# A change to a kernel

A Trainium2 kernel in raw Bass. Each change is traced through the code before it is run; then its result is given, and at the end why.

## The inputs

From the reference program:

~~~python
kernel_name = 'mk_decoder_postln_d1_seqx_r8_688a04'
~~~

The reference program's inputs, by name, type and shape:

~~~text
x: float32 [64, 64, 256]
ctx_2048: float32 [64, 64, 256]
L0_attn_qn_g: float32 [256]
L0_attn_qn_b: float32 [256]
L0_attn_kvn_g: float32 [256]
L0_attn_kvn_b: float32 [256]
L0_attn_Wq: float32 [256, 256]
L0_attn_bq: float32 [256]
L0_attn_Wkv: float32 [256, 512]
L0_attn_bkv: float32 [512]
L0_attn_Wo: float32 [256, 256]
L0_attn_bo: float32 [256]
L0_attn_ln_g: float32 [16]
L0_attn_ln_b: float32 [16]
L0_xattn_w_in: float32 [192, 64]
L0_xattn_b_in: float32 [192]
L0_xattn_w_out: float32 [64, 64]
L0_xattn_b_out: float32 [64]
L0_xattn_w_ct: float32 [64, 64]
L0_xattn_b_ct: float32 [64]
L0_ffn_w_gate_up: float32 [2048, 256]
L0_ffn_w_proj: float32 [256, 1024]
~~~

## The kernel

This version passes the check below. Parts that the changes do not touch are left out, as marked.

~~~python
from contextlib import ExitStack
import numpy as np
import concourse.bass as bass
import concourse.mybir as mybir
F32 = mybir.dt.float32
BF16 = mybir.dt.bfloat16
F16 = mybir.dt.float16
ALU = mybir.AluOpType
ACT = mybir.ActivationFunctionType
AX = mybir.AxisListType.X
NSEQ, SEQ, DIM = 64, 64, 256
ROWS = 128
TILES = NSEQ * SEQ // ROWS
AH, AD = 16, 16
XE, XT, XH, XD = 64, 256, 8, 8
BAND = 64
HID = 1024
# ... lines 18 to 24 stand in the diff
FILL = 9
UNROLL = 3
WCHUNKS = 6
WGROUPS = 1024 // GROUP
CONSTS = 19
class Tile:
    def __init__(self, base, count=None):
        self.base, self.count = base, count
        self.buf = base % UNROLL
        self.first = count is None and base == 0
    def number(self):
        return self.base if self.count is None else self.count * UNROLL + self.base
    def at(self, per_tile, k):
        if self.count is None:
            return self.base * per_tile + k
        return self.count * (UNROLL * per_tile) + (self.base * per_tile + k)
    def dma(self, transfers):
        turn = self.base // UNROLL + 1
# ... lines 43 to 45 left out
    def before(self, tiles=1):
        return Tile(self.base - tiles, self.count)
def steps(eng, step):
    def stages(base, count=None):
        tiles = []
        for lag in range(DEPTH):
            live = count is not None or 0 <= base - lag < TILES
            tiles.append(Tile(base - lag, count) if live else None)
        return tiles
    turns = (TILES - FILL - 1) // UNROLL
    for s in range(FILL):
        step(*stages(s))
    with eng.Fori(0, turns) as i:
        for u in range(UNROLL):
            step(*stages(FILL + u, i))
    for s in range(FILL + turns * UNROLL, TILES + DEPTH - 1):
        step(*stages(s))
def more(tile):
# ... lines 64 to 71 stand in the diff
def build(nc, t):
    ctx = ExitStack()
    with ctx:
        def sb(name, shape, dt=F32):
            return ctx.enter_context(nc.sbuf_tensor(name, shape, dt))
        def sem(name):
            return ctx.enter_context(nc.semaphore(name))
        def hold(eng, semaphore, value):
            eng.wait_ge(semaphore, value)
            if not isinstance(value, int):
                eng.sem_inc(s_passed, 1)
        ident = sb("ident", [128, 128])
        ident16 = sb("ident16", [128, 128], F16)
        identb = sb("identb", [128, 128], BF16)
        causal = sb("causal", [128, 8 * SEQ], BF16)
        cosT = sb("cosT", [128, AD])
        sinT = sb("sinT", [128, 2, AD // 2])
        lncol = sb("lncol", [128, 6])
# ... lines 90 to 136 left out
        q_rows = sb("q_rows", [128, 3, 4, XT], F16)
        k_rows = sb("k_rows", [128, 3, 4, XT], F16)
        v_pad = sb("v_pad", [128, 3, 2, UNITS, 32])
        rowmax = sb("rowmax", [128, 3, 128])
        negmax = sb("negmax", [32, 2, 128], F16)
        prob = sb("prob", [128, UNITS, 2, QW])
# ... lines 143 to 160 left out
        wraw = prob[:, :, :, :].rearrange("p a b c -> p (a b c)").rearrange("p (n c) -> p n c", n=WCHUNKS)
# ... lines 162 to 167 left out
        ps = ctx.enter_context(nc.psum_tensor("ps", [128, 8, 512], F32))
        MXB, STB, OTB, G5, G6, G7 = 0, 2, 4, 5, 6, 7
# ... lines 170 to 187 left out
        names = """a_chain a_mv a_eps a_pow x1_mv x1_eps x1_pow x2_mv x2_eps x2_pow y_mv y_eps y_pow inv_base rot_chain xn xnT_ps xnT
# ... lines 189 to 191 left out
                   st exp sel mx max maxT_ps maxhi maxlo
                   ot_ps ot tr_ps heads heads_c hf_ps hf z_ps zr gated ct_ps xres x2 x2_c
                   xs_hi xs xT_ps xT gate_ps gu_ps tanh hid hid_c sqsum inv hhi hlo hT_ps hT_a hT_v down_ps y3 yout y_c"""
        S = {n: sem("c_" + n) for n in names.split()}
        block = ctx.enter_context(nc.Block())
        @block.sync
        def _(sp):
            rows = lambda dram, tile: dram[bass.ds(tile.number() * ROWS, ROWS), :]
            def load_x(tile):
                sp.dma_start(xin[:, tile.buf, :], rows(t["x"], tile)).then_inc(s_x[tile.buf], 16)
# ... lines 202 to 226 left out
            def step(A, E, M, P, O, C, D):
                if A and more(A):
                    if M:
                        hold(sp, S["xbo"], M.at(1, 1))
                    load_x(A.before(-1))
                if P:
                    if D:
                        hold(sp, S["gated"], D.at(1, 1))
                    sp.dma_start(enc[:, P.buf, :], rows(t["ctx"], P)).then_inc(s_enc[P.buf], 16)
                if A:
                    hold(sp, S["qk"], A.at(2, 2))
                    if P:
                        hold(sp, S["o_ps"], P.at(1, 1))
                    b = A.buf
                    sp.dma_start(v_swap[64:128, b, :, :], v_own[0:64, b, :, :]).then_inc(s_vswap[b], 16)
                    sp.dma_start(v_swap[0:64, b, :, :], v_own[64:128, b, :, :]).then_inc(s_vswap[b], 16)
                if P:
                    hold(sp, S["maxhi"], P.at(1, 1))
                    hold(sp, S["maxlo"], P.at(1, 1))
                    for part in range(2):
                        sp.dma_start(q_rows[24 + part:128:32, P.buf, :, :],
                                     negmax[:, part, :]).then_inc(s_maxrow[P.buf], 16)
                if D:
                    hold(sp, S["yout"], D.at(1, 1))
                    sp.dma_start(rows(t["out"], D), yout[:, D.buf, :]).then_inc(s_out[D.buf], 16)
# ... lines 252 to 254 left out
        @block.tensor
        def _(pe):
            mm, tr = nc.tensor.matmul, nc.tensor.transpose
            pe.wait_ge(s_const, 16 * CONSTS)
            pe.wait_ge(s_setup, 1)
            for c in range(2):
                mm(ps[:, 0, 0:DIM], spread[:, c, :], wqkv[:, c, 0:DIM], start=c == 0, stop=c == 1)
            for c in range(2):
                last = mm(ps[:, 1, :], spread[:, 2 + c, :], wqkv[:, c, DIM:], start=c == 0, stop=c == 1)
            last.then_inc(s_setup, 1)
            def transpose_weights(n):
                pe.wait_ge(s_wq, n + 1)
                if n >= 2:
                    pe.wait_ge(s_wcopied, n - 1)
                for i in range(8):
                    col = (i % 4) * DIM + (i // 4) * 128 if n < 4 else 128 * i
                    last = tr(ps[:, 2 + n % 2, :].bitcast(BF16)[:, 128 * i:128 * i + 128],
                              wq16[:, n % 2, col:col + 128], identb[:, :])
# ... lines 273 to 302 stand in the diff
                if ng == 0 and not tile.first:
                    pe.wait_ge(S["ot"], tile.at(2, 0))
                if ng == 2:
                    pe.wait_ge(S["ot"], tile.at(2, 1))
                cols = (slice(0, QW), slice(64, 256))
                for kb in range(2):
                    for hq in range(4):
                        out = ps[32 * hq:32 * hq + 32, OTB, g * 256:(g + 1) * 256]
                        last = mm(out[:, cols[kb]], v_pad[:, tile.buf, kb, 4 * ng + hq, :], prob[:, 4 * ng + hq, kb, :],
                                  start=kb == 0, stop=kb == 1, skip_group_check=True, tile_position=(0, 32 * hq))
                if g == 1:
                    last.then_inc(S["ot_ps"], 1)
            def step(A, E, M, P, O, C, D):
                def bank_read(*readers):
                    for tile, name, per_tile, k in readers:
                        if tile:
                            return pe.wait_ge(S[name], tile.at(per_tile, k))
                def a_transpose():
                    pe.wait_ge(S["xn"], A.at(1, 1))
                    bank_read((C, "x2_c", 2, 1), (M, "pt", 2, 1), (E, "xnT", 1, 1))
# ... lines 323 to 325 left out
                def a_project_qk():
                    pe.wait_ge(S["xnT"], A.at(1, 1))
                    bank_read((M, "rows", 4, 3), (E, "qk", 2, 1))
                    for i in range(2):
                        last = mm(ps[:, G7, :], xnT[:, i, :], wqkv[:, i, 0:512], start=i == 0, stop=i == 1)
                    last.then_inc(S["qk_ps"], 1)
                def m_project_v():
                    bank_read((M, "rows", 4, 4))
                    for i in range(2):
                        last = mm(ps[:, G5, DIM + 128 * i:DIM + 128 * i + 128],
                                  x1[:, M.buf, 128 * i:128 * i + 128], wx_v[:, :], start=True, stop=True)
                    last.then_inc(S["vproj_ps"], 1)
                def a_project_v():
                    bank_read((M, "rows", 4, 4), (E, "qkT", 1, 1))
                    for i in range(2):
                        last = mm(ps[:, G5, 0:DIM], xnT[:, i, :], wqkv[:, i, 512:768], start=i == 0, stop=i == 1)
                    last.then_inc(S["v_ps"], 1)
                def e_transpose():
                    pe.wait_ge(S["qkn"], E.at(1, 1))
                    bank_read((D, "y3", 1, 1), (C, "hf", 1, 1), (O, "maxlo", 1, 1), (P, "vpad", 1, 1), (E, "qk", 2, 2))
# ... lines 346 to 348 left out
                def e_scores(r):
# ... lines 350 to 352 left out
                    else:
                        bank_read((A, "qk", 2, 1), (M, "rows", 4, 3))
                    mm(ps[:, G6 + r, :], identb[:, :], causal[:, :], start=True, stop=False, skip_group_check=True)
                    for f in range(2):
                        for b in range(2):
                            last = mm(
# ... lines 359 to 374 left out
                def e_values():
                    pe.wait_ge(S["pt"], E.at(2, 2))
                    hold(pe, s_vswap[E.buf], E.dma(2))
                    for half in range(2):
                        if half == 1:
                            hold(pe, S["o_even"], E.at(1, 1))
                        for slot in range(half, AH, 2):
                            h = slot_head(slot)
                            col = 17 * (AH // 2 * half + h // 2)
                            for b in range(2):
                                vals = v_own if b == half else v_swap
                                last = mm(ps[64 * b:64 * b + 64, G7, col:col + 17],
                                          probT_a[64 * half:64 * half + 64, slot // 2, 64 * b:64 * b + 64],
                                          vals[64 * half:64 * half + 64, E.buf, h, :], start=True, stop=True,
                                          tile_position=(64 * half, 64 * b))
                        last.then_inc(S["o_even" if half == 0 else "o_ps"], 1)
                def e_transpose_attn():
                    pe.wait_ge(S["attn"], E.at(1, 1))
                    for i in range(2):
                        last = tr(ps[:, G7, 128 * i:128 * i + 128], attn[:, 128 * i:128 * i + 128], ident[:, :])
                    last.then_inc(S["aT_ps"], 1)
                def e_output():
                    pe.wait_ge(S["aT"], E.at(1, 1))
                    for i in range(2):
                        last = mm(ps[:, G7, DIM:2 * DIM], attnT[:, i, :], wo[:, i, :], start=i == 0, stop=i == 1)
                    last.then_inc(S["wo_ps"], 1)
                def m_project(tile, part):
                    if part == 0:
                        pe.wait_ge(S["x1"], tile.at(1, 1))
                    elif part < 3:
                        pe.wait_ge(S["rows"], tile.at(4, part))
                    else:
                        bank_read((E, "qkT", 1, 1), (D, "y3", 1, 1), (C, "hf", 1, 1), (O, "maxlo", 1, 1), (P, "vpad", 1, 1))
                    for n in range(2):
                        last = mm(ps[:, G5 if part == 3 else G7, XT * n:XT * n + XT],
# ... lines 410 to 416 stand in the diff
                    pe.wait_ge(S["ot"], O.at(2, n + 1))
                    if n == 0:
                        bank_read((C, "hid", 2, 2), (P, "maxlo", 1, 1))
                    else:
                        bank_read((C, "hid", 2, 2), (E, "pt", 2, 1))
                    for i in range(4):
                        last = tr(ps[:, G5 + n, 128 * i:128 * i + 128],
                                  headsT[:, 2 * n + i // 2, 128 * (i % 2):128 * (i % 2) + 128], ident[:, :])
                    last.then_inc(S["tr_ps"], 1)
                def o_features():
                    pe.wait_ge(S["heads"], O.at(2, 2))
                    for i in range(2):
                        last = tr(ps[:, G5, 128 * i:128 * i + 128], heads[:, i, :], ident[:, :])
                    last.then_inc(S["hf_ps"], 1)
                def o_out():
                    pe.wait_ge(S["hf"], O.at(1, 1))
                    bank_read((C, "hT_a", 1, 1), (O, "heads", 2, 2))
                    mm(ps[:, G6, 0:256], wx_out[:, :], heads_f[:, :, :].rearrange("p a b -> p (a b)"),
                       start=True, stop=True).then_inc(S["z_ps"], 1)
                def c_ct():
                    pe.wait_ge(S["gated"], C.at(1, 1))
                    mm(ps[:, G6, 0:256], wx_ct[:, :], gated[:, :], start=True, stop=True).then_inc(S["ct_ps"], 1)
# ... lines 439 to 445 left out
                def c_gate_up(c):
                    gate, up = ((G7, G5), (G5, G6))[c]
                    if c == 0:
                        if C.first:
                            pe.wait_ge(s_wcopied, WCHUNKS)
                        pe.wait_ge(S["xT"], C.at(1, 1))
                        bank_read((E, "sub", 2, 2), (M, "rows", 4, 3), (D, "hid", 2, 1))
                    else:
                        pe.wait_ge(S["hid"], C.at(2, 1))
                    for b, base in ((gate, 0), (up, HID)):
                        if b == up and c == 0:
                            bank_read((P, "maxlo", 1, 1), (D, "y3", 1, 1))
                        if b == up and c == 1:
                            bank_read((E, "pt", 2, 1), (C, "xT", 1, 1))
                        for i in range(4):
                            last = mm(ps[:, b, :], xsplitT[:, i, :],
                                      wgu[:, i % 2, base + 512 * c:base + 512 * c + 512],
                                      start=i == 0, stop=i == 3)
                        last.then_inc(S["gate_ps" if b == gate else "gu_ps"], 1)
                def c_transpose_hidden(part):
                    if part == 0:
                        pe.wait_ge(S["hhi"], C.at(1, 1))
                        bank_read((O, "heads", 2, 2), (C, "hid", 2, 2))
                    else:
                        pe.wait_ge(S["hlo"], C.at(1, 1))
                        bank_read((O, "hf", 1, 1), (C, "hid", 2, 2))
                    for i in range(8):
                        last = tr(bank16(G6 - part)[:, 128 * i:128 * i + 128],
                                  hsplit[:, part, 128 * i:128 * i + 128], ident16[:, :])
                    last.then_inc(S["hT_ps"], 1)
                def c_down():
                    pe.wait_ge(S["hT_a"], C.at(1, 1))
                    pe.wait_ge(S["hT_v"], C.at(1, 1))
                    for i in range(16):
                        last = mm(ps[:, G5, 0:256], hT[:, i // 8, i % 8, :], wproj[:, i % 8, :],
# ... lines 481 to 492 stand in the diff
                        c_ct()
                    if k == 0 and M:
                        m_project(M, 2)
                    if k == 1 and A:
                        a_transpose()
                    if k == 1 and M:
                        m_project(M, 3)
                    if k == 2 and A:
                        a_project_qk()
                    if k == 2 and M:
                        m_project_v()
                    if k == 2 and A:
                        a_project_v()
                    if k == 3 and E:
                        e_scores(0)
                        e_scores(1)
                    if k == 4 and P:
# ... lines 510 to 521 left out
                        o_transpose(0)
                    if k == 10 and E:
                        e_transpose_attn()
                    if k == 11 and E:
                        e_output()
                    if k == 11 and O:
                        o_transpose(1)
                    if k == 12 and C:
                        c_transpose_hidden(0)
                    if k == 13 and O:
                        o_features()
                    if k == 14 and C:
                        c_transpose_hidden(1)
                    if k == 14 and O:
                        o_out()
                    if k == 14 and E:
                        m_project(E, 0)
                    if k == 15 and C:
# ... lines 540 to 548 stand in the diff
                        e_transpose_probs(0)
            steps(pe, step)
        @block.scalar
        def _(act):
            copy = nc.scalar.activation
            act.wait_ge(s_ready, 1)
            def weight_parts(n):
                act.wait_ge(s_wload[n], 16)
                if n >= 2:
                    act.wait_ge(s_wT, n - 1)
                if n >= 1:
                    act.wait_ge(s_wq, n)
# ... lines 561 to 569 stand in the diff
                    act.wait_ge(S["ot_ps"], O.at(2, n + 1))
                    copy(headsT[:, 2 * n:2 * n + 2, :].rearrange("p a b -> p (a b)"), ps[:, OTB, :],
                         ACT.Copy).then_inc(S["ot"], 1)
                def copy_probs(c):
                    act.wait_ge(S["pt_ps"], E.at(2, c + 1))
                    copy(probT_a[:, 4 * c:4 * c + 4, :].rearrange("p a b -> p (a b)"), ps[:, G6 + c, :],
                         ACT.Copy).then_inc(S["pt"], 1)
                for k in range(UNITS):
# ... lines 578 to 586 stand in the diff
                             bias=lncol[:, 1:2], scale=lncol[:, 0:1])
                        for e in range(4):
                            last = copy(kT[:, :, e, :], ps[:, G5, 256:512].rearrange("p (a b) -> p a b", a=2),
                                        ACT.Identity, bias=kgain[:, e, 1:2], scale=kgain[:, e, 0:1])
                        last.then_inc(S["qkT"], 1)
                    if k == 1 and A:
                        act.wait_ge(S["xnT_ps"], A.at(1, 1))
                        copy(xnT[:, :, :].rearrange("p a b -> p (a b)"), ps[:, G6, 0:256], ACT.Copy).then_inc(S["xnT"], 1)
                    if k == 2 and O:
                        copy_values(0)
                    if k == 2 and C:
                        act.wait_ge(S["x2"], C.at(1, 1))
                        copy(xsplit[:, 0, :], x2[:, C.buf, :], ACT.Copy).then_inc(S["xs_hi"], 1)
                    if k == 4 and P:
                        act.wait_ge(S["maxT_ps"], P.at(1, 1))
                        if O:
                            act.wait_ge(s_maxrow[O.buf], O.dma(2))
                        copy(negmax[:, 0, :], ps[0:32, G5, 0:128], ACT.Copy, scale=-1.0).then_inc(S["maxhi"], 1)
                    if k == 5 and C:
                        act.wait_ge(S["xT_ps"], C.at(1, 1))
                        copy(xsplitT[:, :, :].rearrange("p a b -> p (a b)"), bank16(G6)[:, 0:512],
                             ACT.Copy).then_inc(S["xT"], 1)
                    if k == 5 and E:
                        act.wait_ge(S["sub"], E.at(2, 2))
                        copy(prob_a[:, :], prob_a[:, :], ACT.Exp, scale=float(AD) ** -0.5).then_inc(S["expa"], 1)
                    if k == 6 and C:
                        act.wait_ge(S["gate_ps"], C.at(2, 1))
                        copy(th[:, 0, :], ps[:, G7, :], ACT.Tanh, scale=0.5).then_inc(S["tanh"], 1)
                    if k == 6 and E:
                        copy_probs(0)
                    if k == 6 and A:
                        act.wait_ge(S["sq_in"], A.at(1, 1))
                        copy(qk_sq[:, :], rot1[:, :], ACT.Square).then_inc(S["sq"], 1)
                    if k == 8 and E:
                        copy_probs(1)
                    if k == 8 and C:
                        act.wait_ge(S["gate_ps"], C.at(2, 2))
                        copy(th[:, 1, :], ps[:, G5, :], ACT.Tanh, scale=0.5).then_inc(S["tanh"], 1)
                    if k == 9 and C:
                        act.wait_ge(S["hid"], C.at(2, 2))
                        copy(sq_junk[:, :], hid[:, :], ACT.Square, accum_out=hss[:, 0:1]).then_inc(S["sqsum"], 1)
                    if k == 10 and E:
                        act.wait_ge(S["aT_ps"], E.at(1, 1))
                        copy(attnT[:, :, :].rearrange("p a b -> p (a b)"), ps[:, G7, 0:256], ACT.Copy).then_inc(S["aT"], 1)
                    if k == 10 and O:
                        copy_values(1)
                    if k == 11 and C:
                        act.wait_ge(S["inv"], C.at(1, 1))
                        copy(hsplit[:, 0, :], hid[:, :], ACT.Copy, scale=rstd_h).then_inc(S["hhi"], 1)
                    if k == 13 and C:
                        act.wait_ge(S["hT_ps"], C.at(2, 1))
                        copy(hT[:, 0, :, :].rearrange("p a b -> p (a b)"), bank16(G6), ACT.Copy).then_inc(S["hT_a"], 1)
                    if k == 14 and C:
                        act.wait_ge(S["hT_ps"], C.at(2, 2))
                        copy(hT[:, 1, :, :].rearrange("p a b -> p (a b)"), bank16(G5), ACT.Copy).then_inc(S["hT_v"], 1)
                    if k == 14 and O:
                        act.wait_ge(S["z_ps"], O.at(1, 1))
                        copy(zr[:, :], ps[:, G6, 0:256], ACT.Relu, bias=bx_col[:, 4:5]).then_inc(S["zr"], 1)
                    if k % 8 == 0 and quantises(A):
                        weight_parts(2 * A.base + k // 8)
            rstd_h = hss[:, 3:4]
            steps(act, step)
        @block.gpsimd
        def _(pool):
            g = nc.gpsimd
            g.memset(v_pad[:, :, :, :, :], 0.0).then_inc(s_pads, 1)
            g.memset(v_own[:, :, :, :], 1.0).then_inc(s_pads, 1)
            g.memset(rowmax[:, :, :], 0.0).then_inc(s_pads, 1)
            g.memset(minus_half[:, :], -0.5)
            g.memset(expo[:, 0:1], -0.5)
            g.memset(expo[:, 1:2], 0.5)
# ... lines 658 to 664 stand in the diff
                    g.affine_select(out=lead, in_=lead, compare_op=ALU.is_ge, fill=0.0,
                                    base=BAND - 64 * kb, pattern=[[0, 2], [1, cut]], channel_multiplier=-1)
                    last = g.affine_select(out=trail, in_=trail, compare_op=ALU.is_ge, fill=0.0,
                                           base=BAND + 64 * kb - cut, pattern=[[0, 2], [-1, QW - cut]],
                                           channel_multiplier=1)
                last.then_inc(S["sel"], 1)
            def power(slot, tile, ready, eps, done):
                hold(pool, S[ready], tile.at(1, 1))
                g.tensor_scalar(base[:, slot, 0:1], mv[:, slot, 1:2], EPS, None, ALU.add).then_inc(S[eps], 1)
                hold(pool, S[eps], tile.at(1, 1))
                g.tensor_tensor(rstd[:, slot, 0:1], base[:, slot, 0:1], expo[:, 0:1], ALU.pow).then_inc(S[done], 1)
            def power_a(tile):
                mean, var = mv[:, 0, 0:1], mv[:, 0, 1:2]
                hold(pool, S["a_mv"], tile.at(1, 1))
                g.tensor_scalar(base[:, 0, 0:1], var, EPS, None, ALU.add)
                g.tensor_tensor(rot[:, 0:1], mean, mean, ALU.mult).then_inc(S["a_eps"], 1)
                hold(pool, S["a_eps"], tile.at(3, 1))
                g.tensor_tensor(rot[:, 0:1], rot[:, 0:1], var, ALU.add).then_inc(S["a_eps"], 1)
                hold(pool, S["a_eps"], tile.at(3, 2))
                g.tensor_scalar(rot[:, 1:2], rot[:, 0:1], DIM / 4.0 / AD, None, ALU.mult)
                g.tensor_scalar(base[:, 0, 1:2], rot[:, 0:1], DIM / 4.0, None, ALU.mult).then_inc(S["a_eps"], 1)
                hold(pool, S["a_eps"], tile.at(3, 3))
                g.tensor_tensor(rstd[:, 0, 0:2], base[:, 0, 0:2], expo[:, 0:2], ALU.pow).then_inc(S["a_pow"], 1)
            def step(A, E, M, P, O, C, D):
                def rotary():
                    hold(pool, S["qk"], A.at(2, 1))
# ... lines 691 to 699 left out
                def rotary_power(part):
                    if part == 0:
                        hold(pool, S["qkrot"], A.at(1, 1))
                    h = slice(8 * part, 8 * part + 8)
# ... lines 704 to 706 left out
                def rotary_scale():
                    hold(pool, S["pool_r"], A.at(2, 1))
                    g.tensor_scalar(hsum[:, 1, :], hsum[:, 1, :], rstd[:, 0, 1:2], None, ALU.mult).then_inc(S["pool_r"], 1)
                    hold(pool, S["pool_r"], A.at(2, 2))
# ... lines 711 to 714 left out
                for k in range(UNITS):
                    if k == 1 and C:
                        power(2, C, "x2_mv", "x2_eps", "x2_pow")
                    if k == 4 and E:
                        g.tensor_tensor(xbo[:, :], xin[:, E.buf, :], bo[:, :], ALU.add).then_inc(S["xbo"], 1)
                    if k == 5 and D:
                        power(3, D, "y_mv", "y_eps", "y_pow")
                    if k == 6 and O:
                        if C:
                            hold(pool, S["x2_c"], C.at(2, 1))
                        g.tensor_scalar(xres[:, :], x1[:, O.buf, :], bx_col[:, 5:6], None, ALU.add).then_inc(S["xres"], 1)
                    if 8 <= k < 12 and A:
                        rotary_power(k - 8)
                    if k == 10 and C:
                        hold(pool, S["inv_base"], C.at(1, 1))
                        g.tensor_tensor(hss[:, 3:4], hss[:, 2:3], expo[:, 0:1], ALU.pow).then_inc(S["inv"], 1)
                    if k == 12 and E:
                        power(1, E, "x1_mv", "x1_eps", "x1_pow")
                    if k == 12 and A:
# ... lines 734 to 743 stand in the diff
                        hold(pool, S["xs_hi"], C.at(1, 1))
                        g.tensor_tensor(xsplit[:, 1, :], x2[:, C.buf, :], xsplit[:, 0, :], ALU.subtract).then_inc(S["xs"], 1)
                    if k == 15 and O:
                        hold(pool, S["zr"], O.at(1, 1))
                        hold(pool, s_enc[O.buf], O.dma(1))
                        g.tensor_tensor(gated[:, :], zr[:, :], enc[:, O.buf, :], ALU.mult).then_inc(S["gated"], 1)
            pool.wait_ge(s_ready, 1)
            power_a(Tile(0))
            steps(pool, step)
        @block.vector
        def _(dve):
            v = nc.vector
            class Chain:
                def __init__(self, name, tile, per_tile):
                    self.sem, self.tile, self.per_tile, self.k = S[name], tile, per_tile, 0
                def __call__(self, ins):
                    self.k += 1
                    ins.then_inc(self.sem, 1)
                    hold(dve, self.sem, self.tile.at(self.per_tile, self.k))
                def done(self):
                    assert self.k == self.per_tile
            def ln_stats(chain, slot, src):
                chain(v.bn_stats(stat[:, slot, 0:6], src))
                return v.bn_aggr(mv[:, slot, :], stat[:, slot, 0:6])
            def ln_apply(slot, src, dst):
                return v.tensor_scalar(dst, src, mv[:, slot, 0:1], rstd[:, slot, 0:1], ALU.subtract, ALU.mult)
# ... lines 770 to 793 left out
            def quantise(n, part):
                w16 = wq16[:, n % 2, :]
                if part == 1:
                    dve.wait_ge(s_wparts, n + 1)
                    link(v.tensor_reduce(wsum[:, :], g3(wtmp[:, 0, :]), AX, ALU.add))
                    link(v.tensor_scalar(wscale[:, :], wsum[:, :], 1.0 / GROUP, 1e-8, ALU.mult, ALU.max))
                    link(v.tensor_scalar(wcut[:, :], wscale[:, :], 257.0 / 512.0, None, ALU.mult))
                if part == 2:
                    link(v.tensor_tensor(g3(wtmp[:, 0, :]), g3(wtmp[:, 0, :]), over(wcut[:, :]), ALU.is_gt))
                    link(v.tensor_tensor(wtmp[:, 0, :], wtmp[:, 0, :], wtmp[:, 1, :], ALU.mult))
                if part == 3:
                    link(v.tensor_tensor(g3(wtmp[:, 0, :]), g3(wtmp[:, 0, :]), over(wscale[:, :]), ALU.mult))
                    link(v.tensor_tensor(wtmp[:, 0, :], wtmp[:, 0, :], w16, ALU.subtract))
                if part == 4:
                    v.tensor_tensor(w16, w16, wtmp[:, 0, :], ALU.add).then_inc(s_wq, 1)
                if part == 6:
                    dve.wait_ge(s_wT, n + 1)
                    src = ps[:, 2 + n % 2, :].bitcast(BF16)
                    if n < 4:
                        ins = v.tensor_copy(wgu[:, :, 512 * n:512 * n + 512], src.rearrange("p (c n) -> p c n", c=2))
# ... lines 814 to 824 stand in the diff
                dve.wait_ge(s_x[tile.buf], tile.dma(1))
                ln_stats(chain, 0, xin[:, tile.buf, :]).then_inc(S["a_mv"], 1)
                chain.done()
            def a_norm(tile):
                dve.wait_ge(S["a_pow"], tile.at(1, 1))
                ln_apply(0, xin[:, tile.buf, :], xn[:, :]).then_inc(S["xn"], 1)
            def step(A, E, M, P, O, C, D):
                def a_qk():
                    dve.wait_ge(S["qk_ps"], A.at(1, 1))
                    v.tensor_tensor(qk[:, :], ps[:, G7, :], qkv_bias[:, 0:512], ALU.add).then_inc(S["qk"], 1)
                    dve.wait_ge(S["v_ps"], A.at(1, 1))
                    if P:
                        dve.wait_ge(S["o_ps"], P.at(1, 1))
                    v.tensor_tensor(v_own[:, A.buf, :, 0:AD], ps[:, G5, 0:256].rearrange("p (h d) -> p h d", d=AD),
                                    qkv_bias[:, 512:768].rearrange("p (h d) -> p h d", d=AD),
                                    ALU.add).then_inc(S["qk"], 1)
                heads3 = lambda x: x.rearrange("p (h d) -> p h d", d=AD)
                def a_center():
# ... lines 843 to 855 left out
                def e_softmax():
                    scores3 = [ps[:, G6 + r, :].rearrange("p (h k) -> p h k", k=SEQ) for r in range(2)]
                    heads_of = [slice(AH // 2 * r, AH // 2 * r + AH // 2) for r in range(2)]
# ... lines 859 to 870 left out
                    v.reciprocal(arec3, o4[:, :, :, 16]).then_inc(S["attn_c"], 1)
                    dve.wait_ge(S["attn_c"], E.at(3, 3))
                    v.tensor_tensor(attn[:, :].rearrange("p (h a d) -> p a h d", a=2, d=AD), o4[:, :, :, 0:AD],
                                    arec3.unsqueeze(3).broadcast_to([128, 2, AH // 2, AD]), ALU.mult).then_inc(S["attn"], 1)
                def e_x1_stats():
                    chain = Chain("x1_c", E, 2)
                    dve.wait_ge(S["wo_ps"], E.at(1, 1))
                    dve.wait_ge(S["xbo"], E.at(1, 1))
                    chain(v.tensor_tensor(y1[:, :], ps[:, G7, DIM:2 * DIM], xbo[:, :], ALU.add))
                    ln_stats(chain, 1, y1[:, :]).then_inc(S["x1_mv"], 1)
                    chain.done()
                def e_x1():
                    dve.wait_ge(S["x1_pow"], E.at(1, 1))
                    if O:
                        dve.wait_ge(S["xres"], O.at(1, 1))
                    ln_apply(1, y1[:, :], x1[:, E.buf, :]).then_inc(S["x1"], 1)
                def m_rows(tile, part):
                    i, g = part // 2, part % 2
# ... lines 889 to 895 stand in the diff
                                    ALU.add, ALU.mult).then_inc(S["rows_c"], 1)
                    hold(dve, S["rows_c"], tile.at(4, part + 1))
                    v.scalar_tensor_tensor(rows[:, tile.buf, g:4:2, :], proj, bias,
                                           high[:, part % 2, :, :], ALU.add, ALU.subtract).then_inc(S["rows"], 1)
                def m_values():
                    dve.wait_ge(S["vproj_ps"], M.at(1, 1))
                    v.tensor_tensor(v_pad[:, M.buf, :, :, 0:XD],
                                    ps[:, G5, DIM:2 * DIM].rearrange("p (b u d) -> p b u d", b=2, d=XD),
                                    bx_v[:, :].rearrange("p (u d) -> p u d", d=XD).unsqueeze(1)
                                    .broadcast_to([128, 2, UNITS, XD]), ALU.add).then_inc(S["vpad"], 1)
                def p_low():
                    dve.wait_ge(S["maxhi"], P.at(1, 1))
                    v.scalar_tensor_tensor(negmax[:, 1, :], ps[0:32, G5, 0:128], -1.0, negmax[:, 0, :],
                                           ALU.mult, ALU.subtract).then_inc(S["maxlo"], 1)
                def o_heads(n):
                    dve.wait_ge(S["tr_ps"], O.at(2, n + 1))
                    blocks = ps[:, G5 + n, :].rearrange("p (g q h d) -> p g q h d", g=2, q=2, h=4)
                    rec = xrec[:, 16 * n:16 * n + 16].rearrange("p (g q h) -> p g q h", g=2, q=2)
# ... lines 914 to 929 left out
                def c_x2():
                    dve.wait_ge(S["x2_pow"], C.at(1, 1))
                    ln_apply(2, y2[:, :], x2[:, C.buf, :]).then_inc(S["x2"], 1)
# ... lines 933 to 942 left out
                def c_low(half):
                    if half == 0:
                        dve.wait_ge(S["hhi"], C.at(1, 1))
                    h = slice(HID // 2 * half, HID // 2 * half + HID // 2)
                    last = v.scalar_tensor_tensor(hsplit[:, 1, h], hid[:, h], hss[:, 3:4], hsplit[:, 0, h],
                                                  ALU.mult, ALU.subtract)
                    if half == 1:
                        last.then_inc(S["hlo"], 1)
                def d_residual(tile):
                    dve.wait_ge(S["down_ps"], tile.at(1, 1))
                    v.tensor_tensor(y3[:, :], ps[:, G5, 0:256], x2[:, tile.buf, :], ALU.add).then_inc(S["y3"], 1)
                def d_stats():
                    chain = Chain("y_c", D, 1)
                    hold(dve, S["y3"], D.at(1, 1))
                    ln_stats(chain, 3, y3[:, :]).then_inc(S["y_mv"], 1)
                    chain.done()
                def d_out():
                    if D.base >= 3 or D.count is not None:
                        b = D.before(3)
                        dve.wait_ge(s_out[b.buf], b.dma(1))
                    dve.wait_ge(S["y_pow"], D.at(1, 1))
# ... lines 964 to 972 stand in the diff
                        m_rows(M, 2)
                    if k == 1 and M:
                        m_rows(M, 3)
                    if k == 1 and C:
                        c_x2_stats(x2_chain)
                    if k == 2 and A:
                        a_qk()
                    if k == 2 and C:
                        c_x2()
                    if k == 2 and M:
                        m_values()
                    if k == 3 and E:
                        e_softmax()
                    if k == 4 and P:
                        p_low()
                    if k == 4 and D:
                        d_stats()
# ... lines 990 to 1090 left out
~~~

## The check

Each version is built for the chip and then run in the instruction-level simulator with its race detector on. The run must end, and the outputs must be finite and agree with the reference within bounds. A version can fail by a data race, a semaphore race, a deadlock, NaN or inf, wrong values, a read of memory that it has not written, or a refusal by the build. The simulator fills memory that was never written with NaN and refuses most reads of bytes that still belong to an earlier tile.

## Change 1, to the kernel above

~~~diff
--- before.py
+++ after.py
@@ -18,7 +18,8 @@
 GROUP = 64
 UNITS = 16
 QW = 192
-MX_LAG, ST_LAG, PV_LAG = 4, 7, 11
+PAIRS = UNITS // 2
+MX_SLOT, ST_SLOT, PV_SLOT = 4, 10, 14
 EPS = 1e-5
 RMS_EPS = float(np.finfo(np.float32).eps)
 DEPTH = 7
@@ -64,8 +65,15 @@
     return tile.count is not None or tile.base + 1 < TILES
 def quantises(tile):
     return tile and tile.count is None and tile.base < WCHUNKS // 2
-def unit_of(slot, lag, this, last):
-    return (this, slot - lag) if slot >= lag else (last, slot - lag + UNITS)
+def pair_of(slot, first, this, last):
+    if slot % 2:
+        return None, 0
+    return (this, (slot - first) // 2) if slot >= first else (last, (slot - first + UNITS) // 2)
+def group_of(slot, first, this, last):
+    n = (slot - first) % UNITS
+    if n % 4:
+        return None, 0
+    return (this, n // 4) if slot >= first else (last, n // 4)
 def slot_head(slot):
     r, f, e = slot // 8, slot // 4 % 2, slot % 4
     return 8 * f + 4 * r + e
@@ -273,30 +281,35 @@
                 last.then_inc(s_wT, 1)
             pe.wait_ge(s_ready, 1)
             pe.wait_ge(s_pads, 4)
-            def scores(tile, u):
-                ng, hq = u // 4, u % 4
-                q = slice(32 * hq, 32 * hq + 26)
-                if u == 0:
+            halves = (slice(0, 128), slice(0, QW)), (slice(128, 256), slice(64, 256))
+            def scores_ready(tile, p):
+                if p == 0:
                     pe.wait_ge(s_maxrow[tile.buf], tile.dma(2))
-                if not (tile.first and u < 2):
-                    pe.wait_ge(S["exp"], tile.at(UNITS, u - 1))
-                b = STB + u % 2
-                mm(ps[:, b, 0:QW], k_rows[q, tile.buf, ng, 0:128], q_rows[q, tile.buf, ng, 0:QW],
-                   start=True, stop=True)
-                mm(ps[:, b, QW:2 * QW], k_rows[q, tile.buf, ng, 128:256], q_rows[q, tile.buf, ng, 64:256],
-                   start=True, stop=True).then_inc(S["st"], 1)
-            def max_scores(tile, u):
-                ng, hq = u // 4, u % 4
-                q = slice(32 * hq, 32 * hq + 24)
-                if u == 0:
+                if not (tile.first and p == 0):
+                    pe.wait_ge(S["exp"], tile.at(PAIRS, p))
+            def max_ready(tile, p):
+                if p == 0:
                     pe.wait_ge(S["rows"], tile.at(4, 4))
-                if not (tile.first and u < 2):
-                    pe.wait_ge(S["max"], tile.at(UNITS, u - 1))
-                b = MXB + u % 2
-                mm(ps[:, b, 0:QW], q_rows[q, tile.buf, ng, 0:128], k_rows[q, tile.buf, ng, 0:QW],
-                   start=True, stop=True)
-                mm(ps[:, b, QW:2 * QW], q_rows[q, tile.buf, ng, 128:256], k_rows[q, tile.buf, ng, 64:256],
-                   start=True, stop=True).then_inc(S["mx"], 1)
+                if not (tile.first and p == 0):
+                    pe.wait_ge(S["max"], tile.at(PAIRS, p))
+            def scores(tile, p, half):
+                own, others = halves[half]
+                for j in range(2):
+                    ng, hq = (2 * p + j) // 4, (2 * p + j) % 4
+                    q = slice(32 * hq, 32 * hq + 26)
+                    last = mm(ps[:, STB + j, QW * half:QW * half + QW], k_rows[q, tile.buf, ng, own],
+                              q_rows[q, tile.buf, ng, others], start=True, stop=True)
+                if half == 1:
+                    last.then_inc(S["st"], 1)
+            def max_scores(tile, p, half):
+                own, others = halves[half]
+                for j in range(2):
+                    ng, hq = (2 * p + j) // 4, (2 * p + j) % 4
+                    q = slice(32 * hq, 32 * hq + 24)
+                    last = mm(ps[:, MXB + j, QW * half:QW * half + QW], q_rows[q, tile.buf, ng, own],
+                              k_rows[q, tile.buf, ng, others], start=True, stop=True)
+                if half == 1:
+                    last.then_inc(S["mx"], 1)
             def values(tile, ng):
                 g = ng % 2
                 pe.wait_ge(S["sel"], tile.at(UNITS // 2, 2 * ng + 2))
@@ -410,7 +423,7 @@
                                   wx_qk[:, part, n, :], x1[:, tile.buf, :], start=True, stop=True)
                     last.then_inc(S["proj_ps"], 1)
                 def p_transpose_max():
-                    pe.wait_ge(S["max"], P.at(UNITS, UNITS))
+                    pe.wait_ge(S["max"], P.at(PAIRS, PAIRS))
                     bank_read((M, "vpad", 1, 1), (D, "y3", 1, 1))
                     tr(ps[:, G5, 0:128], rowmax[:, P.buf, :], ident[:, :]).then_inc(S["maxT_ps"], 1)
                 def o_transpose(n):
@@ -481,12 +494,17 @@
                                   start=i == 0, stop=i == 15)
                     last.then_inc(S["down_ps"], 1)
                 for k in range(UNITS):
-                    tile, u = unit_of(k, ST_LAG, P, O)
-                    if tile:
-                        scores(tile, u)
-                    tile, u = unit_of(k, MX_LAG, M, P)
-                    if tile:
-                        max_scores(tile, u)
+                    st_tile, st_pair = pair_of(k, ST_SLOT, P, O)
+                    mx_tile, mx_pair = pair_of(k, MX_SLOT, M, P)
+                    if st_tile:
+                        scores_ready(st_tile, st_pair)
+                    if mx_tile:
+                        max_ready(mx_tile, mx_pair)
+                    for half in range(2):
+                        if st_tile:
+                            scores(st_tile, st_pair, half)
+                        if mx_tile:
+                            max_scores(mx_tile, mx_pair, half)
                     if k == 0 and E:
                         e_transpose()
                     if k == 0 and C:
@@ -540,9 +558,9 @@
                         c_down()
                     if k == 15 and E:
                         m_project(E, 1)
-                    tile, u = unit_of(k, PV_LAG, P, O)
-                    if tile and u % 4 == 3:
-                        values(tile, u // 4)
+                    tile, ng = group_of(k, PV_SLOT, P, O)
+                    if tile:
+                        values(tile, ng)
                     if k == 6 and C:
                         c_gate_up(0)
                     if k == 6 and E:
@@ -561,9 +579,9 @@
                 copy(wq16[:, n % 2, :], wraw[:, n, :], ACT.Copy)
                 copy(wtmp[:, 0, :], wraw[:, n, :], ACT.Abs)
                 copy(wtmp[:, 1, :], wraw[:, n, :], ACT.Sign).then_inc(s_wparts, 1)
-            def exp(tile, u):
-                act.wait_ge(S["st"], tile.at(UNITS, u + 1))
-                copy(prob[:, u, :, :].rearrange("p a b -> p (a b)"), ps[:, STB + u % 2, 0:2 * QW],
+            def exp(tile, p):
+                act.wait_ge(S["st"], tile.at(PAIRS, p + 1))
+                copy(prob[:, 2 * p:2 * p + 2, :, :].rearrange("p u a b -> p u (a b)"), ps[:, STB:STB + 2, 0:2 * QW],
                      ACT.Exp, scale=float(XD) ** -0.5).then_inc(S["exp"], 1)
             def step(A, E, M, P, O, C, D):
                 def copy_values(n):
@@ -578,9 +596,9 @@
                     if k == 13 and O:
                         act.wait_ge(S["hf_ps"], O.at(1, 1))
                         copy(heads_f[:, :, :].rearrange("p a b -> p (a b)"), ps[:, G5, 0:256], ACT.Copy).then_inc(S["hf"], 1)
-                    tile, u = unit_of(k, ST_LAG, P, O)
+                    tile, p = pair_of(k, ST_SLOT, P, O)
                     if tile:
-                        exp(tile, u)
+                        exp(tile, p)
                     if k == 0 and E:
                         act.wait_ge(S["qkT_ps"], E.at(1, 1))
                         copy(qT[:, :, :].rearrange("p a b -> p (a b)"), ps[:, G5, 0:256], ACT.Identity,
@@ -658,7 +676,7 @@
             pool.wait_ge(s_pads, 3)
             g.memset(v_pad[:, :, :, :, XD:XD + 1], 1.0).then_inc(s_pads, 1)
             def select(tile, chunk):
-                hold(pool, S["exp"], tile.at(UNITS, 2 * chunk + 2))
+                hold(pool, S["exp"], tile.at(PAIRS, chunk + 1))
                 u = slice(2 * chunk, 2 * chunk + 2)
                 for kb, cut in ((0, 64), (1, 128)):
                     lead, trail = prob[:, u, kb, 0:cut], prob[:, u, kb, cut:QW]
@@ -734,10 +752,9 @@
                         rotary_scale()
                     if k == 14 and A and more(A):
                         power_a(A.before(-1))
-                    if k % 2 == 0:
-                        tile, u = unit_of(k, ST_LAG + 1, P, O)
-                        if tile:
-                            select(tile, u // 2)
+                    tile, p = pair_of(k, ST_SLOT, P, O)
+                    if tile:
+                        select(tile, p)
                     if k == 2 and A:
                         rotary()
                     if k == 2 and C:
@@ -814,11 +831,12 @@
                     else:
                         ins = v.tensor_copy(wproj[:, :, 128 * (n - 4):128 * (n - 4) + 128], src.rearrange("p (c n) -> p c n", c=8))
                     ins.then_inc(s_wcopied, 1)
-            def unit_max(tile, u):
-                dve.wait_ge(S["mx"], tile.at(UNITS, u + 1))
-                ng, hq = u // 4, u % 4
-                v.tensor_reduce(rowmax[:, tile.buf, 8 * hq + 2 * ng:8 * hq + 2 * ng + 2],
-                                ps[:, MXB + u % 2, 0:2 * QW].rearrange("p (a b) -> p a b", a=2),
+            def pair_max(tile, p):
+                dve.wait_ge(S["mx"], tile.at(PAIRS, p + 1))
+                ng, hq = p // 2, 2 * (p % 2)
+                of_head = rowmax[:, tile.buf, 0:32].rearrange("p (h c) -> p h c", h=4)
+                v.tensor_reduce(of_head[:, hq:hq + 2, 2 * ng:2 * ng + 2],
+                                ps[:, MXB:MXB + 2, 0:2 * QW].rearrange("p j (a b) -> p j a b", a=2),
                                 AX, ALU.max).then_inc(S["max"], 1)
             def a_stats(tile):
                 chain = Chain("a_chain", tile, 1)
@@ -889,7 +907,7 @@
                     bank, rows = (G5 if part == 3 else G7), (q_rows, k_rows)[i]
                     dve.wait_ge(S["proj_ps"], tile.at(4, part + 1))
                     if part == 0 and O:
-                        dve.wait_ge(S["st"], O.at(UNITS, UNITS))
+                        dve.wait_ge(S["st"], O.at(PAIRS, PAIRS))
                     proj = ps[:, bank, :].rearrange("p (n t) -> p n t", n=2)
                     bias = bx_col[:, part:part + 1]
                     v.tensor_scalar(high[:, part % 2, :, :], proj, bias, bx_col[:, 6 + i:7 + i],
@@ -964,9 +982,9 @@
                     ln_apply(3, y3[:, :], yout[:, D.buf, :]).then_inc(S["yout"], 1)
                 x2_chain = rotary_chain = None
                 for k in range(UNITS):
-                    tile, u = unit_of(k, MX_LAG, M, P)
+                    tile, p = pair_of(k, MX_SLOT, M, P)
                     if tile:
-                        unit_max(tile, u)
+                        pair_max(tile, p)
                     if k == 0 and C:
                         x2_chain = c_x2_residual()
                     if k == 0 and M:
~~~

### Trace

1. The diff, hunk by hunk.
 - Constants: lags 4, 7, 11 become slots 4, 10, 14, and PAIRS = 8.
 - `pair_of` and `group_of` replace `unit_of`.
 - PE `scores` and `max_scores` work on pairs and halves, using banks 2,3 and 0,1, with one `st`/`mx` increment per pair.
 - `p_transpose_max` waits for PAIRS.
 - The PE slot loop hoists both readiness waits and interleaves the matmuls.
 - `values` is called through `group_of`.
 - ACT `exp` reads two banks and writes two units of `prob`.
 - Pool `select` has a new count and slot.
 - DVE `pair_max` reads banks 0,1 and writes four `rowmax` columns.
 - `m_rows` waits for `O.at(PAIRS, PAIRS)`.

2. Slot tables, by hand.
 - MX: k=4,6..14 give M pairs 0..5; k=0,2 give P pairs (0-4+16)//2=6 and 7.
 - ST: k=10,12,14 give P pairs 0,1,2; k=0,2,4,6,8 give O pairs 3..7. Odd slots give None.
 - Values: k=14 gives P group 0; k=2,6,10 give n=4,8,12, so O groups 1,2,3.
 - The old code had u=k-11 with u%4==3, giving the same four slots 14, 2, 6, 10. `copy_values(0)` at ACT k=2 and `copy_values(1)` at k=10 therefore keep their relation to bank OTB.

3. Do the counts agree? `st`, `mx`, `exp` and `max` each rise 8 times per tile. `exp` waits `tile.at(PAIRS, p + 1)` and `pair_max` the same. PE waits `tile.at(PAIRS, p)`: tile 0 p=1 waits 1, tile 1 p=0 waits 8, and tile 31 p=7 waits 255. In the loop, `at` gives count*24+base*8+k, which matches. `select` waits `chunk + 1`. `sel` already rose 8 times per tile, and `values` still waits 2*ng+2 under `UNITS // 2`.

4. Are two banks safe with one wait? PE writes banks 2 and 3 for pair p only after `exp` of pair p-1, which read both. Banks 0 and 1 are handled likewise through `max`. Tile 0 pair 0 has no earlier reader of this kind. Banks 2,3 previously held weight transposes. The first scores now come at s=3, k=10 instead of k=7 and 8, still behind `s_maxrow`, whose chain includes DVE `p_low` at k=4. The ordering toward weight copies is no weaker than before, though the schedule of quantise part 6 is left out.

5. Row tiles: pair p uses hq=0,1 or 2,3. Could two row tiles write one bank together, which the Trainium skill's PSUM page names as a collision? `ps[:, STB + j, ...]` gives bank 2 only row tile hq and bank 3 only hq+1, in both halves. MXB + j does the same. The next row tile on a bank sits behind `exp` or `max`. Within a pair, no bank mixes row tiles.

6. The increment is only on the last matmul (j=1, half=1). Does it cover the other three, two of them in another row group? The TensorE page says matmuls complete in program order even when tiles overlap, so it covers them. In half 1, `start=True` clears the bank's written bits but not its data, and nothing accumulates on half 0.

7. Operands.
 - `exp` input `ps[:, 2:4, 0:384]` is [128,2,384]; the output `prob[:, 2p:2p+2]` flattened is [128,2,384].
 - `pair_max` input is [128,2,2,192], reduced over X to [128,2,2].
 - Its output is `of_head[:, hq:hq+2, 2ng:2ng+2]`, columns 8*hq+2*ng. For p=3: ng=1, hq=2, columns 18,19,26,27. Old units 6 and 7 gave 8*2+2=18 and 8*3+2=26, the same.
 - ACT and DVE reads across PSUM banks by one instruction are allowed on TRN2. The fp32 `prob` output is in SBUF.

8. Matmul contents: `halves[0]` is own 0:128 with others 0:192; `halves[1]` is 128:256 with 64:256. These match the old k/q slices, with output columns 0:192 and 192:384.

9. Reuse of `prob`. At k=10 ACT writes units 0,1 of P while PE group 3 of O reads units 12..15: disjoint. Group 0 of the earlier tile was issued at the previous step's k=14, before the `st` that releases this exp, and PE had waited `sel` there, so Pool is done too. The alias `wraw` is read by ACT only for A.base<3, steps 0..2. The first exp is at s=3, behind its wait on `st`; PE's `transpose_weights` waited `s_wq` before that, which DVE raises after its wait on `s_wparts`.

10. Is `rows` overwritten too early? `m_rows` part 0 of tile E writes the buffer of O (three tiles back) after `S["st"]` reaches `O.at(8, 8)`. That comes at PE k=8, before `m_project(E, 0)` at k=14. For P, max pair 7 is at k=2 and `p_transpose_max` at k=4 waits all 8. Rows 24 and 25 arrive after maxhi and maxlo, and scores pair 0 at k=10 waits `s_maxrow` 2. `v_pad` of M shares a buffer with C, whose group 3 ended a step earlier; the `vproj_ps` wait orders it.

11. Deadlock: does a hoisted wait close a ring? At even slot k, old PE waited for exp and max of slot k-2; the new code waits for the same slots. At k=10 the previous exp is O pair 7 at k=8. Scores now additionally stand behind `max` of slot k-2, DVE's first act in that slot. No printed DVE work before it needs a later `st`.

12. `select` moved later against `values`.
 - Group 0 at k=14 now needs Pool k=12, behind `power(1, E, ...)`. PE already waits `x1` in `m_project(E, 0)` at k=14 before `values`, so that chain was already required.
 - Group 3 at k=10 needs Pool k=8, behind `rotary_power(0)` and its `qkrot` hold. The DVE slot that raises `qkrot` is left out. Its inputs are printed at A's k=2 projections and ACT k=6, all ahead of PE k=10.
 - Group 1 needs k=0 and group 2 needs k=4, behind `xs_hi` and `rotary`, both fed by slot 2.

13. Do odd slots lose cover? PE no longer waits on `exp` and `max` there. Printed G5..G7 writes have their own waits: `m_project` on `x1`, on `rows` or through `bank_read`, `o_transpose` through `bank_read`, `c_ct` on `gated`, `o_out` on `hf` and on `hT_a` or `heads`. In the odd slots none of them waits on `exp` or `max`. The hold count is unchanged at eight selects per tile.

14. Weighing: no fault follows from the printed lines. The riskiest access is two row tiles streaming together into banks 2,3 beside the two-bank exp read; `pe.wait_ge(S["exp"], tile.at(PAIRS, p))` and the bank index `STB + j` close it. The remaining doubt is the unprinted slot of `qkrot`, which could make a ring. The forecast is that the version passes.

Verdict before the run: it passes the check (chance of passing: 85 in 100).

### Result

The version passed the check. It also gave the right result on a Trainium2 chip.

## Why change 1 passed

A near version deadlocked:

~~~text
DeadlockException: Deadlock detected!
simulate(): machine quiescent with 43 timeline(s) still parked — deadlock:
  core 0 I-1071: parked on SemWait { wait: SyncWait { sync_type: semaphore, id: 177, ant_name: Some("c_rows"), wait_mode: sem_ge_imm, wait_value: Some(13), wait_reg: None }, receive_overhead_ns: 29 }
  core 0 I-117: parked on SemWait { wait: SyncWait { sync_type: semaphore, id: 151, ant_name: Some("c_qk"), wait_mode: sem_ge_imm, wait_value: Some(12), wait_reg: None }, receive_overhead_ns: 0 }
[cut]
~~~

From that version to this one:

~~~diff
--- before.py
+++ after.py
@@ -908,5 +908,5 @@
                     dve.wait_ge(S["proj_ps"], tile.at(4, part + 1))
                     if part == 0 and O:
-                        dve.wait_ge(S["st"], O.at(UNITS, UNITS))
+                        dve.wait_ge(S["st"], O.at(PAIRS, PAIRS))
                     proj = ps[:, bank, :].rearrange("p (n t) -> p n t", n=2)
                     bias = bx_col[:, part:part + 1]
~~~

The change makes `S["st"]` rise once per pair, 8 per tile, so each reader of that count must be rescaled. The easiest to miss is on the Vector queue: `dve.wait_ge(S["st"], O.at(PAIRS, PAIRS))` in `m_rows`, which protects the `q_rows` and `k_rows` buffer shared by E and O.

At step 4, O is tile 0 and the wait asks for 8. PE issues tile 0's pair 7 at k=8, then P's pairs at k=10, 12 and 14, so 11 increments are available before `m_project(E, 1)` at k=15.

The near version differs only in that line, `O.at(UNITS, UNITS)`, which asks for 16. Without it `rows` is not raised for E, tile 3. The message shows a wait on `c_rows` for 13. That equals `tile.at(4, 1)` for tile 3, likely PE in `m_project(E, 1)`. PE is in order, so `st` stays at 11. The wait on `c_qk` for 12 equals `A.at(2, 2)` for tile 5, likely the sync queue one step further on. The instruction ids are not mapped in print.

The rule comes from the code: a threshold must use the producer's increments per tile. The chip result is a separate run that was right.

The trace in hindsight. The forecast was right. Step 10 decided it: `S["st"]` reaches `O.at(8, 8)` at PE k=8, before `m_project(E, 0)` at k=14. Step 3 supplied the eight increments per tile.

Step 12 is false for one group: "Group 1 needs k=0 and group 2 needs k=4, behind `xs_hi` and `rotary`". The select at Pool k=0 is issued before slot 2, and the k=2 select is issued ahead of both `rotary` and the `xs_hi` hold in that slot, so of the selects at k=0, 2 and 4 only group 2's k=4 select stands behind them in its step.

Step 12 also rested on the left-out slot that raises `qkrot`; the pass settles that no ring closed there in the simulated run. Step 10 used the call place of `m_rows` part 0, which is not printed either.

To carry over. When a change merges work so that a semaphore rises fewer times per tile, recompute every wait on it on every engine, including buffer-reuse waits far from the rewritten code, and check the first trip's threshold against the increments the producer can issue before it needs that waiter.
